# A change to a kernel

A Trainium2 kernel in raw Bass. Each change is traced through the code before it is run; then its result is given, and at the end why.

## The inputs

From the reference program:

~~~python
kernel_name = 'mk_gps_d1_gnn_r16_032e58'
~~~

The reference program's inputs, by name, type and shape:

~~~text
x: float32 [3125, 256]
src: int32 [103125]
dst: int32 [103125]
edge_type_8: int32 [103125]
L0_gnn_weights: float32 [3, 8, 256, 256]
L0_gnn_roots: float32 [3, 256, 256]
L0_gnn_biases: float32 [3, 256]
L0_mix_W_qkv: float32 [256, 384]
L0_mix_W_out: float32 [128, 256]
L0_mix_b_out: float32 [256]
L0_ffn_Wr: float32 [256, 8]
L0_ffn_br: float32 [8]
L0_ffn_ln_g: float32 [8, 256]
L0_ffn_ln_b: float32 [8, 256]
L0_ffn_W1: float32 [8, 256, 1024]
L0_ffn_b1: float32 [8, 1024]
L0_ffn_W2: float32 [8, 1024, 256]
L0_ffn_b2: float32 [8, 256]
~~~

## The kernel

This version passes the check below. Parts that the changes do not touch are left out, as marked.

~~~python
import concourse.bass as bass
from concourse import mybir
from collections import namedtuple
from contextlib import ExitStack
F32 = mybir.dt.float32
I32 = mybir.dt.int32
U32 = mybir.dt.uint32
ALU = mybir.AluOpType
ACT = mybir.ActivationFunctionType
AXX = mybir.AxisListType.X
P = 128
N_NODES, D = 3125, 256
KD = D // P
NT = -(-N_NODES // P)
NP = NT * P
LAST = N_NODES - (NT - 1) * P
TG = 5
NG = NT // TG
REL, LAYERS = 8, 3
EDGES = 103125
ETILES = -(-EDGES // P)
SPAN = 33
CH = 11
CPS = SPAN // CH
NSPAN = -(-ETILES // SPAN)
LAST_SPAN = ETILES - (NSPAN - 1) * SPAN
CHUNKS = -(-ETILES // CH)
# ... lines 28 to 31 left out
SLOTS_G = CPS * CH
WN = 16
WC = WN * REL
# ... lines 35 to 58 left out
EXP, HF = 8, 1024
HC = HF // P
TOPK = 2
SLOT_T = (TOPK * N_NODES + EXP * (P - 1)) // P
# ... lines 63 to 77 stand in the diff
IOTA = 512
def gps_layer(nc, x, src, dst, etype, gw, groots, gbias, wqkv, wout, bout,
              Wr, br, ln_g, ln_b, W1, b1, W2, b2, out):
    ctx = ExitStack()
    with ctx:
        ctx.enter_context(nc.allow_non_contiguous_dma(reason="short bias and window columns"))
        def sb(name, shape, dt=F32):
            return ctx.enter_context(nc.sbuf_tensor(name, shape, dt))
        rows_dram = [nc.dram_tensor(f"rows_dram{i}", (NP, D), F32).ap() for i in range(LAYERS)]
        xs_dram = nc.dram_tensor("xs_dram", (XS_T * P, D), F32).ap()
# ... lines 88 to 91 left out
        ones = sb("ones", [P, P])
        zcol = sb("zcol", [P, 1])
        iota_w = sb("iota_w", [P, IOTA])
# ... lines 95 to 97 left out
        mv2 = sb("mv2", [P, NT, 2])
# ... lines 99 to 111 left out
        tile_base = sb("tile_base", [P, EXP])[:, :]
        pending = sb("pending", [P, EXP])[:, :]
        arena = sb("arena", [P, ARENA])
        used = [0]
        def carve(n):
            a = arena[:, used[0]:used[0] + n]
            used[0] += n
            assert used[0] <= ARENA, used[0]
            return a
# ... lines 121 to 167 left out
        nkmax = carve(1)
# ... lines 169 to 177 stand in the diff
        pr = carve(NT * EXP).rearrange("p (t e) -> p t e", t=NT)
        top = carve(NT * 8).rearrange("p (t e) -> p t e", t=NT)
        rmax = carve(NT)
# ... lines 181 to 186 left out
        hitc = carve(TOPK * EXP).rearrange("p (c e) -> p c e", c=TOPK)
        prodc = carve(TOPK * EXP).rearrange("p (c e) -> p c e", c=TOPK)
        chosen = carve(EXP)
# ... lines 190 to 216 stand in the diff
        w1e = carve(KD * HF).rearrange("p (k n) -> p k n", k=KD)
        w2e = carve(HC * D).rearrange("p (q n) -> p q n", q=HC)
        b2e = [carve(D) for _ in range(2)]
        hTe = carve(HF).rearrange("p (q n) -> p q n", q=HC)
# ... lines 221 to 224 left out
        bank = [ctx.enter_context(nc.psum_tensor(f"bank{i}", [P, 512], F32)) for i in range(8)]
        EDGE_BANKS = (0, 1, 2)
        E_HID, E_OUT = 6, 5
        NODE_BANK, LAST_BANK, TURN_BANK, ROUTER_BANK = 3, 6, 4, 5
        PREP_BANKS, CTX_BANK, IOTA_BANK = (5, 6), 3, 7
# ... lines 230 to 243 left out
        S = {n: ctx.enter_context(nc.semaphore(n)) for n in names}
# ... lines 245 to 248 left out
        s_w2 = ctx.enter_context(nc.semaphore("w2_in"))
# ... lines 250 to 256 left out
        s_back = [ctx.enter_context(nc.semaphore(f"back_in{c}")) for c in range(4)]
        block = ctx.enter_context(nc.Block())
        def wait(eng, s, v):
            if isinstance(v, int) and v <= 0:
                return
            eng.wait_ge(S[s] if isinstance(s, str) else s, v)
# ... lines 263 to 276 left out
        def last_spans(eng, body):
# ... lines 278 to 282 left out
            body(Span(NSPAN - 2, PAIRS, 1))
            body(Span(NSPAN - 1, PAIRS, 0))
# ... lines 285 to 291 stand in the diff
            return isinstance(v, int) and v == n
        def is_last(s):
            return is_int(s.m, NSPAN - 1)
# ... lines 295 to 316 left out
        def _(sp):
# ... lines 318 to 357 left out
            def early_load(k, c):
# ... lines 359 to 362 left out
                wait(sp, "e_turned", s - 1)
                sp.wait_ge(S["scat_st"], 16 * TOPK * (k + FROM - 1))
                sp.dma_start(xs[c], slot_rows(xs_dram, t)).then_inc(s_xe[c], 16)
# ... lines 366 to 369 left out
                sp.dma_start(w2e, W2.rearrange("e (q p) n -> e p q n", p=P)[bass.ds(e, 1)].rearrange("o p q n -> p (o q) n")).then_inc(s_w2e, 16)
                wait(sp, "e_done", s - 1)
                sp.dma_start(b2e[c], b2[bass.ds(e, 1), :].to_broadcast([P, D])).then_inc(s_b2e[c], 16)
            def early_store(k, c):
                s = 2 * k + c
                wait_apart(sp, "e_done", s + 1)
                t = sp.value_load(slot_t[0:1, bass.ds(s, 1)], min_val=0, max_val=EXP * NT - 1)
                sp.dma_start(slot_rows(xs_dram, t), orow[c]).then_inc(s_ye[c], 16)
            early_load(0, 0)
            early_load(0, 1)
            early_store(0, 0)
            with sp.Fori(1, EARLY // 2) as k:
                early_load(k, 0)
# ... lines 383 to 393 stand in the diff
                    sp.dma_start(w1s[c][:, k, :], W1[bass.ds(e, 1), k * P:(k + 1) * P, :].rearrange("o p n -> p (o n)")).then_inc(s_w1[c], 16)
# ... lines 395 to 407 stand in the diff
                sp.dma_start(slot_rows(xs_dram, t), orow[c]).then_inc(s_ys[c], 16)
            def feed(i, c, first, last):
# ... lines 410 to 425 left out
            for c in range(2):
                sp.wait_ge(s_ye[c], 16 * (EARLY // 2))
                sp.wait_ge(s_ys[c], 16 * (TAIL // 2))
# ... lines 429 to 437 left out
        def _(pool):
# ... lines 439 to 445 left out
            nc.gpsimd.memset(ones[:, :], 1.0).then_inc(S["const"], 1)
# ... lines 447 to 460 left out
            for l in range(LAYERS):
                if l > 0:
                    pool.wait_ge(S["rows_st"], 16 * NT * l)
                def gather(slot):
# ... lines 465 to 478 stand in the diff
                    def span(s):
                        for a, n in chunks_of(s):
                            wait(pool, "ix_ready", CHUNKS * l + CPS * s.m + a + 1)
                            pool.nop(nofuse=True)
# ... lines 483 to 493 stand in the diff
                        pool.nop(nofuse=True)
                        for j in range(n):
                            gather(CH * h + j)
                    with pool.Fori(0, NT) as t:
                        first = (NT * l + t) * CHUNKS
                        with pool.Fori(0, CHUNKS // 2 - 1) as p:
                            chunk(first + 2 * p, 0, CH)
                            chunk(first + 2 * p + 1, 1, CH)
                        chunk(first + CHUNKS - 2, 0, CH)
# ... lines 503 to 509 stand in the diff
                pool.wait_ge(s_ys[c], 16 * (TAIL // 2))
            for g in range(NG):
                for c in range(TOPK):
                    b = (2 * g + c) % 4
                    if g >= 2:
                        pool.wait_ge(S["combined"], TOPK * TG * (g - 1))
                    for j in range(TG):
                        nc.gpsimd.indirect_dma_start(out=back[b][:, j, :], out_offset=None, in_=xs_dram,
                                                     in_offset=bass.IndirectOffsetOnAxis(ap=pos[:, g * TG + j, c:c + 1], axis=0)).then_inc(s_back[b], 16)
        @block.scalar
        def _(act):
# ... lines 521 to 578 left out
            def sigmoid(l, t):
# ... lines 580 to 583 left out
                nc.scalar.activation(hn, node_bank(t)[:, 0:D], ACT.Sigmoid).then_inc(S["hn_made"], 1)
# ... lines 585 to 588 left out
            def y_back(t):
                wait(act, "y_turned", t + 1)
                wait_apart(act, "router_mm", t)
                nc.scalar.copy(turned_y, bank[TURN_BANK][:, 0:D].rearrange("p (k n) -> p k n", k=KD)).then_inc(S["y_out"], 1)
            def early_gelu(s, h):
                e = act.value_load(slot_e[0:1, bass.ds(s, 1)], min_val=0, max_val=EXP - 1)
                if h == 0:
                    wait(act, "e_out", s)
                act.wait_ge(S["e_hid"], 2 * s + h + 1)
                for q in range(HC // 2):
# ... lines 599 to 605 stand in the diff
                else:
# ... lines 607 to 612 stand in the diff
                act.wait_ge(s_first[g], 16)
            act.wait_ge(S["agg_clean"], 1)
            for l in range(LAYERS):
                final = l == LAYERS - 1
# ... lines 617 to 619 left out
                with act.If(outside < 1):
                    def span(s):
# ... lines 622 to 628 left out
                        for u in range(tiles_of(s)):
# ... lines 630 to 655 left out
                            if u % CH == CH - 1 and not is_last(s):
                                a = u // CH
                                if not (is_int(s.m, NSPAN - 2) and a == 2):
                                    ring(l, s, a + CPS, a, LAST_CHUNK if is_int(s.m, NSPAN - 2) and a == 1 else CH)
                    (last_spans if final else spans)(act, span)
                    after_node(l, NT - 2)
# ... lines 662 to 668 stand in the diff
                            x_stage(t)
# ... lines 670 to 673 left out
                    def chunk(g, q, h, n):
                        wait(act, "tile_mm", g * ETILES + 1 + (0 if is_int(q, 0) else CH * (q - 1)))
# ... lines 676 to 702 left out
                    if final:
                        def early_pair(k):
                            for c in range(2):
                                for h in range(2):
# ... lines 707 to 714 stand in the diff
                    act.wait_ge(S["out_mm"], turn)
                for h in range(2):
                    act.wait_ge(S["hid_mm"], 2 * n + h + 1)
                    for q in range(HC // 2):
# ... lines 719 to 727 stand in the diff
        @block.vector
        def _(dve):
            chain = [0]
            def link(ins):
                chain[0] += 1
                ins.then_inc(S["chain_v"], 1)
                dve.wait_ge(S["chain_v"], chain[0])
# ... lines 735 to 744 left out
            nc.vector.scalar_tensor_tensor(out=e_loc, in0=e_typ, scalar=float(WN), in1=e_off, op0=ALU.mult, op1=ALU.add).then_inc(S["edges_made"], 1)
# ... lines 746 to 806 left out
            def mix_context():
# ... lines 808 to 811 left out
                for h in range(HEADS):
                    r = slice(h * DH, (h + 1) * DH)
                    last = nc.vector.tensor_copy(ctxT[r, r], bank[CTX_BANK][r, r])
                last.then_inc(S["ctx_out"], 1)
                dve.wait_ge(S["mctx_mm"], 1)
                nc.vector.tensor_scalar(mctx, bank[PREP_BANKS[1]][:, 0:D], krec, None, ALU.mult).then_inc(S["mctx_out"], 1)
# ... lines 818 to 823 left out
            def x2_node(t):
                wait(dve, "xn2_made", t)
                wait(dve, "hn_made", NT * (LAYERS - 1) + t + 1)
# ... lines 827 to 831 left out
            def y_node(t):
# ... lines 833 to 835 left out
                nc.vector.tensor_scalar(yrow, tile_of(xtok, t), mv[:, 0, 0:1], rstd[:, 0:1],
                                        ALU.subtract, ALU.mult).then_inc(S["y_made"], 1)
                wait(dve, "y_made", t + 1)
# ... lines 839 to 849 stand in the diff
                wait_apart(dve, "route_step", 8 * t + n)
            def route(t):
# ... lines 852 to 859 left out
                if is_int(t, NT - 1):
                    link(nc.vector.tensor_tensor(chosen, hitc[:, 0, :], hitc[:, 1, :], ALU.add))
# ... lines 862 to 868 stand in the diff
                route_step(t, 6, nc.vector.tensor_tensor(before, counts[:, 0:EXP], row_base, ALU.add))
                route_step(t, 7, nc.vector.tensor_tensor(prodc, hitc, before.unsqueeze(1).to_broadcast([P, TOPK, EXP]), ALU.mult))
                route_step(t, 8, nc.vector.tensor_reduce(out=spos, in_=prodc, op=ALU.add, axis=AXX))
# ... lines 872 to 879 stand in the diff
                wait_apart(dve, "routed", t + 1)
# ... lines 881 to 883 left out
            def pick_slot(s):
                pick_step(s, 1, nc.vector.max(picked, pending))
                pick_step(s, 2, nc.vector.max_index(pickedi, picked, pending))
                nc.vector.tensor_copy(slot_e[:, bass.ds(s, 1)], pickedi[:, 0:1])
                pick_step(s, 3, nc.vector.tensor_copy(pickedf, pickedi))
                pick_step(s, 4, nc.vector.tensor_scalar(pick, iota_w[:, 0:EXP], pickedf[:, 0:1], None, ALU.is_equal))
                pick_step(s, 5, nc.vector.tensor_tensor(pickt, pick, tile_base, ALU.mult))
                pick_step(s, 6, nc.vector.tensor_reduce(out=picktf, in_=pickt, op=ALU.add, axis=AXX))
                nc.vector.tensor_copy(slot_t[:, bass.ds(s, 1)], picktf)
# ... lines 893 to 898 stand in the diff
                wait(dve, "e_hid", 2 * s - 2)
                dve.wait_ge(S["e_turned"], s + 1)
                for j in range(KD):
# ... lines 902 to 920 stand in the diff
                    k = (PAIRS + 1) * l + (t - 1) // 2 + 1 if isinstance(t, int) else (PAIRS + 1) * l + odd[0] + 1
# ... lines 922 to 927 left out
            def clean(l, t, at):
                wait(dve, "node_mm", NT * l + t + 1)
                if l == LAYERS - 1 and isinstance(t, int) and t >= NT - 2:
                    nc.vector.memset(zsig[:, 0:1], 0.0).then_inc(S["agg_zero"], 1)
# ... lines 932 to 938 left out
            for l in range(LAYERS):
                final = l == LAYERS - 1
# ... lines 941 to 944 left out
                with dve.If(outside < 1):
# ... lines 946 to 952 left out
                    def span(s):
# ... lines 954 to 961 left out
                        for a, tiles in chunks_of(s):
                            _, wins = nc.values_load_multi_w_load_instructions(
                                win_row[0:1, bass.ds(SPAN * s.m + CH * a, tiles)], engines=(dve.engine,), min_val=0, max_val=RING - 1,
                                skip_runtime_bounds_check_because="masked when they were made")
                            for j in range(tiles):
# ... lines 967 to 977 left out
                                if not is_first(s):
                                    if final and u == X2:
                                        x2_node(t)
# ... lines 981 to 992 stand in the diff
                                            pick_slot(2 * picks(s) + c)
                                if final and early(s) is not None:
                                    for c in range(2):
# ... lines 996 to 1002 stand in the diff
                                    mix_key(u - KEYS)
# ... lines 1004 to 1010 left out
# ... lines 1011 to 1025 stand in the diff
                    if l == 0:
# ... lines 1027 to 1035 left out
                    nc.vector.memset(gbase[:, 1:2], float(IOTA)).then_inc(S["gen_base"], 1)
                    def general(t):
                        g = NT * l + t
                        wait_apart(dve, "gen_base", (NT + 2) * l + t + 2)
                        with dve.Fori(0, ETILES) as n:
# ... lines 1041 to 1043 left out
                            nc.vector.tensor_tensor(gcol, code[:, bass.ds(n, 1)].to_broadcast([P, 2]), gbase, ALU.subtract).then_inc(S["gen_col"], 1)
                            dve.wait_ge(S["gen_col"], g * ETILES + n + 1)
                            dve.nop(nofuse=True)
# ... lines 1047 to 1053 stand in the diff
                    with dve.Fori(1, NT - 1) as t:
                        general(t)
# ... lines 1056 to 1090 stand in the diff
                link(nc.vector.reciprocal(rrec, rsum))
                link(nc.vector.tensor_tensor(pr, pr, bc(rrec), ALU.mult))
                for t in range(NT):
                    last = nc.vector.max(top[:, t, :], pr[:, t, :])
                link(last)
                link(nc.vector.tensor_tensor(rsum, top[:, :, 0], top[:, :, 1], ALU.add))
                link(nc.vector.reciprocal(rrec, rsum))
                link(nc.vector.tensor_tensor(top[:, :, 0:2], top[:, :, 0:2], rrec.unsqueeze(2).to_broadcast([P, NT, 2]), ALU.mult))
# ... lines 1099 to 1107 left out
            def slot(i, more):
                for c in range(2):
# ... lines 1110 to 1112 left out
                    e = dve.value_load(tail_e[0:1, bass.ds(s, 1)], min_val=0, max_val=EXP - 1)
# ... lines 1114 to 1127 stand in the diff
            for g in range(NG):
                for c in range(TOPK):
# ... lines 1130 to 1133 left out
                    for j in range(TG):
                        t = g * TG + j
                        nc.vector.scalar_tensor_tensor(out=xtok[:, t, :], in0=back[b][:, j, :], scalar=top[:, t, c:c + 1],
                                                       in1=xtok[:, t, :], op0=ALU.mult, op1=ALU.add).then_inc(S["combined"], 1)
        @block.tensor
        def _(pe):
# ... lines 1140 to 1148 left out
            nc.tensor.matmul(bank[6][:, 0:1], ones[:, :], e_viol[:, 0:1], start=True, stop=True).then_inc(S["viol_sum"], 1)
            pe.wait_ge(S["edge_back"], 6)
            pe.wait_ge(S["flag_set"], 1)
            def turn(b, rows, signal):
# ... lines 1153 to 1217 left out
            def y_turn(t, e=None):
                wait(pe, "y_out", t)
                if e is not None:
                    wait(pe, "e_back", e)
                wait_apart(pe, "y_made", t + 1)
                turn(TURN_BANK, yrow, "y_turned")
            def router(t, e=None):
                wait(pe, "sel_back", t)
                if e is not None:
                    wait(pe, "e_done", e)
                wait_apart(pe, "y_out", t + 1)
                o = bank[ROUTER_BANK][:, 0:EXP]
                for k in range(KD):
                    nc.tensor.matmul(o, turned_y[:, k, :], wr_sb[:, k, :], start=k == 0, stop=False)
                nc.tensor.matmul(o, ones[0:1, :], br_sb[0:1, :], start=False, stop=True).then_inc(S["router_mm"], 1)
            def dealt(t):
                wait_apart(pe, "sel_made", t + 1)
                o = bank[ROUTER_BANK]
                nc.tensor.matmul(o[:, 2 * EXP:3 * EXP], tri[:, :], chosen, start=True, stop=True).then_inc(S["sel_mm"], 1)
                nc.tensor.matmul(o[:, 3 * EXP:4 * EXP], ones[:, :], chosen, start=True, stop=True).then_inc(S["sel_mm"], 1)
            def early_turn(k, c, y):
                s = 2 * k + c
                pe.wait_ge(s_xe[c], 16 * (k + 1))
                wait(pe, "e_back", s)
                wait_apart(pe, "y_out", y)
                turn(TURN_BANK, xs[c], "e_turned")
            def early_hidden(k, c, h):
                s = 2 * k + c
                if h == 0:
                    pe.wait_ge(s_w1e, 16 * KD * (s + 1))
                    wait(pe, "e_back", s + 1)
                wait_apart(pe, "e_act", 2 * s + h)
                for q in range(HC // 2):
                    for j in range(KD):
# ... lines 1252 to 1272 stand in the diff
                    node_piece(l, t, p, 0, general)
            pe.wait_ge(S["gb_in"], 16)
            pe.wait_ge(S["mixw_in"], 48)
            for l in range(LAYERS):
                final = l == LAYERS - 1
# ... lines 1278 to 1281 left out
                with pe.If(outside < 1):
                    def span(s):
                        t = s.m - 1
                        pieces = LAST_PIECES if is_last(s) else PIECES
                        for a, tiles in chunks_of(s):
                            for j in range(tiles):
# ... lines 1288 to 1309 left out
                                if final and early(s) is not None:
                                    for c in range(2):
                                        at = places(s)[c]
                                        if u == at["turn"]:
                                            early_turn(early(s), c, s.m - 1)
                                        for h in range(2):
# ... lines 1316 to 1322 stand in the diff
                                    qkv(s.m)
# ... lines 1324 to 1327 left out
                        if l == 1 and is_first(s):
# ... lines 1329 to 1344 stand in the diff
                        def prep(t):
# ... lines 1346 to 1354 left out
                    def general(t):
                        g = NT * l + t
                        wait(pe, "stage_full", KD * g)
# ... lines 1358 to 1361 left out
                        def tile(slot, n, turn):
                            pe.wait_ge(s_gath[slot], 16 * (fills(slot) * g + turn + 1))
# ... lines 1364 to 1386 left out
                    if final:
                        def early_pair(k):
                            for c in range(2):
# ... lines 1390 to 1396 stand in the diff
                pe.wait_ge(s_xs[c], 16 * load)
                turn(0, xs[c], "xs_turned")
            def hidden(n, c, load):
                pe.wait_ge(S["xs_back"], n + 1)
                pe.wait_ge(s_w1[c], 32 * load)
                for q in range(HC):
                    o = bank[1 + 2 * c + q // 4][:, q % 4 * P:(q % 4 + 1) * P]
                    for k in range(KD):
                        m = nc.tensor.matmul(o, w1s[c][:, k, q * P:(q + 1) * P], xsT[c][:, k, :], start=k == 0, stop=k == KD - 1)
                    if q % 4 == 3:
                        m.then_inc(S["hid_mm"], 1)
            def outer(s, c, e):
                wait(pe, "out_back", s - 1)
                for q in range(HC):
                    if q % 4 == 0:
                        wait_apart(pe, "hid_act", 2 * s + q // 4 + 1)
# ... lines 1413 to 1437 stand in the diff
def kernel(**inputs):
# ... lines 1439 to 1452 left out
~~~

## The check

Each version is built for the chip and then run in the instruction-level simulator with its race detector on. The run must end, and the outputs must be finite and agree with the reference within bounds. A version can fail by a data race, a semaphore race, a deadlock, NaN or inf, wrong values, a read of memory that it has not written, or a refusal by the build. The simulator fills memory that was never written with NaN and refuses most reads of bytes that still belong to an earlier tile. The race detector takes semaphore waits and drains, with what follows from them, as order. Queue order serves between TensorE's matmuls and transposes, except in the row-tile case below; on another engine it does not order a compute instruction's write after an earlier compute instruction's read, whatever the distance. It also counts as data races, when nothing orders them, two engines on one PSUM bank and 32-partition quadrant, reads included; two matmuls from different row tiles of one tiling mode into one bank and quadrant; and two Pool instructions in which different Q7 cores both read or both write the same 16 partitions, the cores being counted from each operand's start partition. A wait on an engine's compute instruction covers its earlier compute instructions. Most reads of SBUF or PSUM bytes last written under another tensor's name are refused, padding included.

## Change 1, to the kernel above

~~~diff
--- before.py
+++ after.py
@@ -63,15 +63,15 @@
 FROM = 6
 EARLY = 2 * (NSPAN - 1 - FROM)
 TAIL = SLOT_T - EARLY
-TB = TAIL // 2
+KNOWN = 2
 PAD_T = EXP * NT + TAIL + 1
 XS_T = PAD_T + 4
 ZERO_T = XS_T // NT
-assert TAIL % 2 == 0 and TB % 2 == 0 and XS_T == ZERO_T * NT
+assert TAIL % 2 == 0 and XS_T == ZERO_T * NT
 RT, RT_MM, RT_POS = 2, 4, 6
 PICK = (9, 12)
 PLACE = (dict(turn=0, scale=1, h0=3, h1=7, out=16, bias=18), dict(turn=17, scale=19, h0=21, h1=24, out=28, bias=30))
-LAST_PLACE = (dict(turn=0, scale=1, h0=2, h1=5, out=8, bias=9), dict(turn=3, scale=4, h0=9, h1=11, out=13, bias=13))
+LAST_PLACE = (dict(turn=0, scale=1, h0=2, h1=5, out=8, bias=9), dict(turn=-1, scale=-1, h0=-1, h1=-1, out=-1, bias=-1))
 EPS = 1e-5
 ARENA = 38300
 FFW = 3 * EXP + 2
@@ -169,9 +169,10 @@
         ksum = carve(1)
         krec = carve(1)
         used[0] = 0
+        w1s = [carve(KD * HF).rearrange("p (k n) -> p k n", k=KD) for _ in range(2)]
         w2q = [carve(EXP * D) for _ in range(HC)]
         b2_all = carve(EXP * D)
-        w1s = [carve(KD * HF).rearrange("p (k n) -> p k n", k=KD) for _ in range(2)]
+        assert 2 * KD * HF + HC // 2 * EXP * D <= SLOTS_G * (D + WC)
         assert used[0] <= mark
         used[0] = mark
         lg = carve(NT * EXP).rearrange("p (t e) -> p t e", t=NT)
@@ -190,27 +191,27 @@
         counts = carve(2 * EXP)
         before = carve(EXP)
         spos = carve(TOPK)
-        posc = carve(TOPK).bitcast(I32)
+        posc = [carve(TOPK).bitcast(I32) for _ in range(2)]
         picked = carve(8)
         pickedi = carve(8).bitcast(U32)
         pickedf = carve(8)
         pick = carve(EXP)
         pickt = carve(EXP)
         picktf = carve(1)
-        slot_e = carve(EARLY).bitcast(I32)
-        slot_t = carve(EARLY).bitcast(I32)
+        slot_e = carve(SLOT_T).bitcast(I32)
+        slot_t = carve(SLOT_T).bitcast(I32)
+        tail_e, tail_t = slot_e[:, EARLY:SLOT_T], slot_t[:, EARLY:SLOT_T]
+        REST_T = TAIL - KNOWN
         cnt_i = carve(EXP).bitcast(I32)
         ntl = carve(EXP)
         tend = carve(EXP)
-        past = carve(TAIL * EXP).rearrange("p (s e) -> p s e", s=TAIL)
-        tail_e = carve(TAIL).bitcast(I32)
-        tail_ef = carve(TAIL)
-        tail_t = carve(TAIL).bitcast(I32)
-        tail_tf = carve(TAIL)
-        zsig = carve(2)
+        past = carve(REST_T * EXP).rearrange("p (s e) -> p s e", s=REST_T)
+        rest_ef = carve(REST_T)
+        rest_tf = carve(REST_T)
+        zsig = carve(3)
         yrow = carve(D)
         turned_y = carve(KD * P).rearrange("p (k n) -> p k n", k=KD)
-        xn2 = carve(D)
+        xn2 = [carve(D) for _ in range(2)]
         xs = [carve(D) for _ in range(2)]
         orow = [carve(D) for _ in range(2)]
         xsT = [carve(D).rearrange("p (k n) -> p k n", k=KD) for _ in range(2)]
@@ -285,7 +286,7 @@
         def early(s):
             return None if isinstance(s.m, int) and s.m <= FROM else s.m - FROM - 1
         def picks(s):
-            return None if isinstance(s.m, int) and (s.m < FROM or s.m == NSPAN - 1) else s.m - FROM
+            return None if isinstance(s.m, int) and s.m < FROM else s.m - FROM
         def places(s):
             return LAST_PLACE if is_last(s) else PLACE
         def is_int(v, n):
@@ -383,11 +384,6 @@
                 early_store(k - 1, 1)
                 early_load(k, 1)
                 early_store(k, 0)
-            sp.wait_ge(S["low_free"], 1)
-            for q in range(HC):
-                sp.dma_start(w2q[q].rearrange("p (e n) -> p e n", e=EXP), W2.rearrange("e (q p) n -> q p e n", p=P)[q]).then_inc(s_w2, 16)
-            sp.dma_start(b2_all, b2.rearrange("(o e) n -> o (e n)", o=1).to_broadcast([P, EXP * D])).then_inc(S["b2_in"], 16)
-            early_store(EARLY // 2 - 1, 1)
             def load_weights(s, c):
                 e = sp.value_load(tail_e[0:1, bass.ds(s, 1)], min_val=0, max_val=EXP - 1)
                 for k in range(KD):
@@ -395,13 +391,25 @@
             def load_rows(s, c):
                 t = sp.value_load(tail_t[0:1, bass.ds(s, 1)], min_val=0, max_val=PAD_T - 1)
                 sp.dma_start(xs[c], slot_rows(xs_dram, t)).then_inc(s_xs[c], 16)
+            def second_weights(q):
+                sp.dma_start(w2q[q].rearrange("p (e n) -> p e n", e=EXP), W2.rearrange("e (q p) n -> q p e n", p=P)[q]).then_inc(s_w2, 16)
+            sp.wait_ge(S["picked"], EARLY + KNOWN)
+            sp.wait_ge(S["low_free"], 1)
+            for c in range(KNOWN):
+                load_weights(c, c)
+            for q in range(HC // 2):
+                second_weights(q)
+            sp.wait_ge(S["scat_st"], 16 * TOPK * (NT - 2))
+            sp.wait_ge(S["e_turned"], EARLY)
+            for c in range(KNOWN):
+                load_rows(c, c)
+            sp.wait_ge(S["low_free"], 2)
+            for q in range(HC // 2, HC):
+                second_weights(q)
+            sp.dma_start(b2_all, b2.rearrange("(o e) n -> o (e n)", o=1).to_broadcast([P, EXP * D])).then_inc(S["b2_in"], 16)
+            early_store(EARLY // 2 - 1, 1)
             sp.wait_ge(S["slots_made"], 1)
-            sp.wait_ge(S["e_turned"], EARLY)
-            for c in range(2):
-                load_weights(c, c)
             sp.wait_ge(S["scat_st"], 16 * TOPK * NT)
-            for c in range(2):
-                load_rows(c, c)
             def store_rows(s, c):
                 sp.wait_ge(S["out_back"], s + 1)
                 t = sp.value_load(tail_t[0:1, bass.ds(s, 1)], min_val=0, max_val=PAD_T - 1)
@@ -465,14 +473,14 @@
                     nc.gpsimd.indirect_dma_start(
                         out=gath[:, slot, :], out_offset=None, in_=rows_dram[l],
                         in_offset=bass.IndirectOffsetOnAxis(ap=idx_ring[:, slot:slot + 1], axis=0)).then_inc(s_gath[slot], 16)
-                def scatter(t):
+                def scatter(t, b):
                     if is_int(t, 0):
                         pool.wait_ge(S["zero_st"], 16 * NT)
                     wait(pool, "xn2_made", t + 1)
                     wait_apart(pool, "routed", t + 1)
                     for c in range(TOPK):
-                        nc.gpsimd.indirect_dma_start(out=xs_dram, out_offset=bass.IndirectOffsetOnAxis(ap=posc[:, c:c + 1], axis=0),
-                                                     in_=xn2, in_offset=None).then_inc(S["scat_st"], 16)
+                        nc.gpsimd.indirect_dma_start(out=xs_dram, out_offset=bass.IndirectOffsetOnAxis(ap=posc[b][:, c:c + 1], axis=0),
+                                                     in_=xn2[b], in_offset=None).then_inc(S["scat_st"], 16)
                 final = l == LAYERS - 1
                 outside = pool.value_load(flag[0:1, 0:1], min_val=0, max_val=1)
                 with pool.If(outside < 1):
@@ -483,11 +491,11 @@
                             for j in range(n):
                                 gather(CH * a + j)
                         if final and not (is_int(s.m, 0) or is_int(s.m, 1)):
-                            scatter(s.m - 2)
+                            scatter(s.m - 2, s.par)
                     (last_spans if final else spans)(pool, span)
                     if final:
-                        scatter(NT - 2)
-                        scatter(NT - 1)
+                        scatter(NT - 2, NT % 2)
+                        scatter(NT - 1, 1 - NT % 2)
                 with pool.Else():
                     def chunk(q, h, n):
                         wait(pool, "ix_ready", q + 1)
@@ -503,7 +511,7 @@
                         chunk(first + CHUNKS - 1, 1, LAST_CHUNK)
                         if final:
                             pool.wait_ge(S["zero_st"], 16 * NT)
-                            scatter(t)
+                            scatter(t, 0)
                 pool.nop(nofuse=True)
             for c in range(2):
                 pool.wait_ge(s_ye[c], 16 * (EARLY // 2))
@@ -599,7 +607,7 @@
                     m = nc.scalar.activation(hTe[:, h * HC // 2 + q, :], bank[E_HID][:, q * P:(q + 1) * P], ACT.Gelu,
                                              bias=b1c[:, bass.ds(e, 1), h * HC // 2 + q])
                 m.then_inc(S["e_act"], 1)
-            def after_node(l, t):
+            def after_node(l, t, late=False):
                 if l < LAYERS - 1:
                     hidden_rows(l, t)
                     turned_back(l, t)
@@ -607,6 +615,9 @@
                     sigmoid(l, t)
                     deviation(t, 0)
                     deviation(t, 1)
+                    if late:
+                        for h in range(2):
+                            early_gelu(EARLY - 1, h)
                     y_back(t)
             act.wait_ge(S["flag_set"], 1)
             for g in range(NG):
@@ -662,7 +673,7 @@
                     if l == 1:
                         q_stage(NT - 2)
                         q_stage(NT - 1)
-                    after_node(l, NT - 1)
+                    after_node(l, NT - 1, final)
                 with act.Else():
                     if l == 0:
                         def prep(t):
@@ -707,8 +718,7 @@
                                     early_gelu(2 * k + c, h)
                         steps(act, EARLY // 2, early_pair)
                 act.nop(nofuse=True)
-            act.wait_ge(S["router_in"], 1)
-            nc.scalar.activation(pr, lg, ACT.Exp).then_inc(S["router_exp"], 1)
+            act.wait_ge(S["picked"], EARLY + KNOWN)
             def gelu(n, c, turn):
                 e = act.value_load(tail_e[0:1, bass.ds(n, 1)], min_val=0, max_val=EXP - 1)
                 if turn is not None:
@@ -719,9 +729,11 @@
                         m = nc.scalar.activation(hTq[c][:, h * HC // 2 + q, :], bank[1 + 2 * c + h][:, q * P:(q + 1) * P], ACT.Gelu,
                                                  bias=b1c[:, bass.ds(e, 1), h * HC // 2 + q])
                     m.then_inc(S["hid_act"], 1)
+            gelu(0, 0, None)
+            act.wait_ge(S["router_in"], 1)
+            nc.scalar.activation(pr, lg, ACT.Exp).then_inc(S["router_exp"], 1)
+            gelu(1, 1, None)
             act.wait_ge(S["slots_made"], 1)
-            gelu(0, 0, None)
-            gelu(1, 1, None)
             with act.Fori(1, TAIL // 2) as i:
                 for c in range(2):
                     gelu(2 * i + c, c, 2 * i + c - 1)
@@ -839,11 +851,11 @@
                 norm_step(t, 4, nc.vector.bn_stats(stats[:, 1, :], yrow))
                 norm_step(t, 5, nc.vector.bn_aggr(mv2[:, 0, :], stats[:, 1, :]))
                 nc.vector.tensor_scalar(mv2[:, 0, 1:2], mv2[:, 0, 1:2], EPS, None, ALU.add).then_inc(S["x2_var"], 1)
-            def xn2_node(t):
+            def xn2_node(t, b, free):
                 wait(dve, "x2_sd", 2 * t + 2)
                 norm_step(t, 6, nc.vector.reciprocal(rstd2[:, 0:1], rstd2[:, 0:1]))
-                wait(dve, "scat_st", 16 * TOPK * t)
-                nc.vector.tensor_scalar(xn2, yrow, mv2[:, 0, 0:1],
+                wait(dve, "scat_st", 16 * TOPK * free)
+                nc.vector.tensor_scalar(xn2[b], yrow, mv2[:, 0, 0:1],
                                         rstd2[:, 0:1], ALU.subtract, ALU.mult).then_inc(S["xn2_made"], 1)
             def route_step(t, n, ins):
                 ins.then_inc(S["route_step"], 1)
@@ -862,7 +874,7 @@
                     nc.vector.tensor_scalar(chosen, chosen, node_in[:, NT - 1:NT], None, ALU.mult).then_inc(S["sel_made"], 1)
                 else:
                     nc.vector.tensor_tensor(chosen, hitc[:, 0, :], hitc[:, 1, :], ALU.add).then_inc(S["sel_made"], 1)
-            def route_pos(t):
+            def route_pos(t, b, free):
                 wait(dve, "sel_mm", 2 * t + 2)
                 nc.vector.tensor_copy(counts, bank[ROUTER_BANK][:, 2 * EXP:4 * EXP]).then_inc(S["sel_back"], 1)
                 wait_apart(dve, "sel_back", t + 1)
@@ -872,8 +884,8 @@
                 if is_int(t, NT - 1):
                     link(nc.vector.tensor_scalar(spos, spos, node_in[:, NT - 1:NT], None, ALU.mult))
                     link(nc.vector.tensor_tensor(spos, spos, pad_pos[:, :, NT - 1], ALU.add))
-                wait(dve, "scat_st", 16 * TOPK * t)
-                nc.vector.tensor_copy(posc, spos)
+                wait(dve, "scat_st", 16 * TOPK * free)
+                nc.vector.tensor_copy(posc[b], spos)
                 nc.vector.tensor_copy(pos[:, bass.ds(t, 1), :].rearrange("p o c -> p (o c)"), spos)
                 nc.vector.tensor_tensor(row_base, row_base, counts[:, EXP:2 * EXP], ALU.add)
                 nc.vector.tensor_tensor(pending, pending, counts[:, EXP:2 * EXP], ALU.add).then_inc(S["routed"], 1)
@@ -893,6 +905,7 @@
                 nc.vector.tensor_tensor(tile_base, tile_base, pick, ALU.add)
                 nc.vector.scalar_tensor_tensor(out=pending, in0=pick, scalar=float(-P), in1=pending, op0=ALU.mult, op1=ALU.add).then_inc(S["picked"], 1)
                 wait_apart(dve, "picked", s + 1)
+            early_o = bank[E_OUT][:, D:2 * D]
             def early_scale(k, c):
                 s = 2 * k + c
                 e = dve.value_load(slot_e[0:1, bass.ds(s, 1)], min_val=0, max_val=EXP - 1)
@@ -902,19 +915,21 @@
                     m = nc.vector.tensor_scalar(xsT[c][:, j, :], bank[TURN_BANK][:, j * P:(j + 1) * P], gcols[:, bass.ds(e, 1), j],
                                                 bcols[:, bass.ds(e, 1), j], ALU.mult, ALU.add)
                 m.then_inc(S["e_back"], 1)
-            def early_bias(k, c):
+            def early_bias(k, c, o):
                 s = 2 * k + c
                 wait(dve, s_ye[c], 16 * k)
                 dve.wait_ge(s_b2e[c], 16 * (k + 1))
                 dve.wait_ge(S["e_out"], s + 1)
-                nc.vector.tensor_tensor(orow[c], bank[E_OUT][:, D:2 * D], b2e[c], ALU.add).then_inc(S["e_done"], 1)
-            def after_node(l, t):
+                nc.vector.tensor_tensor(orow[c], o, b2e[c], ALU.add).then_inc(S["e_done"], 1)
+            def after_node(l, t, b, free, late=False):
                 if l == LAYERS - 1:
                     x2_node(t)
                     y_node(t)
-                    xn2_node(t)
+                    xn2_node(t, b, free)
                     route(t)
-                    route_pos(t)
+                    if late:
+                        early_bias(EARLY // 2 - 1, 1, bank[EDGE_BANKS[2]][:, 0:D])
+                    route_pos(t, b, free)
             def whole(l, t, odd, n):
                 wait(dve, "tile_add", n)
                 if odd:
@@ -981,12 +996,12 @@
                                     if final and u == YN:
                                         y_node(t)
                                     if final and u == XN2:
-                                        xn2_node(t)
+                                        xn2_node(t, 1 - s.par, t - 1)
                                 if final and not (is_first(s) or is_int(s.m, 1)):
                                     if u == RT:
                                         route(s.m - 2)
                                     if u == RT_POS:
-                                        route_pos(s.m - 2)
+                                        route_pos(s.m - 2, s.par, s.m - 3)
                                 if final and picks(s) is not None:
                                     for c in range(2):
                                         if u == PICK[c]:
@@ -996,7 +1011,7 @@
                                         if u == places(s)[c]["scale"]:
                                             early_scale(early(s), c)
                                         if u == places(s)[c]["bias"]:
-                                            early_bias(early(s), c)
+                                            early_bias(early(s), c, early_o)
                                 if l == 0 and u == PREP["bias"]:
                                     bias_in(s.m)
                                 if l == 1 and is_first(s) and 0 <= u - KEYS < NT:
@@ -1011,15 +1026,19 @@
                     (last_spans if final else spans)(dve, span)
                     dve.wait_ge(S["tile_add"], ETILES * (l + 1))
                     nc.vector.memset(zcol[:, :], 0.0).then_inc(S["node_ready"], 1)
+                    if final:
+                        nc.vector.memset(zsig[:, 1:2], 0.0).then_inc(S["low_free"], 1)
                     clean(l, NT - 2, P)
-                    after_node(l, NT - 2)
+                    after_node(l, NT - 2, NT % 2, NT - 3)
+                    if final:
+                        early_scale(EARLY // 2 - 1, 1)
                     clean(l, NT - 1, 0)
                     if final:
-                        nc.vector.memset(zsig[:, 1:2], 0.0).then_inc(S["low_free"], 1)
+                        nc.vector.memset(zsig[:, 2:3], 0.0).then_inc(S["low_free"], 1)
                     if l == 1:
                         mix_node(NT - 2)
                         mix_node(NT - 1)
-                    after_node(l, NT - 1)
+                    after_node(l, NT - 1, 1 - NT % 2, NT - 2, final)
                 links_fast = chain[0]
                 with dve.Else():
                     chain[0] = links
@@ -1047,7 +1066,7 @@
                             nc.vector.tensor_scalar(ghot[:, 0:IOTA], iota_w[:, :], gcol[:, 0:1], None, ALU.is_equal)
                             nc.vector.tensor_scalar(ghot[:, IOTA:2 * IOTA], iota_w[:, :], gcol[:, 1:2], None, ALU.is_equal).then_inc(S["hot_ready"], 1)
                         nc.vector.tensor_scalar(gbase, gbase, float(TC), None, ALU.add).then_inc(S["gen_base"], 1)
-                        after_node(l, t)
+                        after_node(l, t, 0, t)
                         if l == 1:
                             mix_node(t)
                     general(0)
@@ -1056,35 +1075,19 @@
                     general(NT - 1)
                     if final:
                         nc.vector.memset(zsig[:, 1:2], 0.0).then_inc(S["low_free"], 1)
+                        nc.vector.memset(zsig[:, 2:3], 0.0).then_inc(S["low_free"], 1)
                         def early_pair(k):
                             for c in range(2):
                                 pick_slot(2 * k + c)
                             for c in range(2):
                                 early_scale(k, c)
-                                early_bias(k, c)
+                                early_bias(k, c, early_o)
                         steps(dve, EARLY // 2, early_pair)
+                        for c in range(KNOWN):
+                            pick_slot(EARLY + c)
                     links_general = chain[0]
                     chain[0] = links_fast
                     assert links_general == links_fast, (links_general, links_fast)
-            link(nc.vector.tensor_scalar(cnt_i, pending, float(P - 1), None, ALU.add))
-            link(nc.vector.tensor_scalar(cnt_i, cnt_i, 7, None, ALU.arith_shift_right))
-            link(nc.vector.tensor_copy(ntl, cnt_i))
-            link(nc.vector.tensor_tensor_scan(tend, ones[:, 0:EXP], ntl, 0.0, ALU.mult, ALU.add))
-            nc.vector.tensor_tensor(tile_base, tile_base, tend, ALU.subtract)
-            link(nc.vector.tensor_tensor(past, iota_w[:, 0:TAIL].unsqueeze(2).to_broadcast([P, TAIL, EXP]),
-                                         tend.unsqueeze(1).to_broadcast([P, TAIL, EXP]), ALU.is_ge))
-            nc.vector.tensor_reduce(out=tail_ef, in_=past, op=ALU.add, axis=AXX)
-            link(nc.vector.tensor_tensor(tile_base, tile_base, ntl, ALU.add))
-            link(nc.vector.tensor_scalar(tail_ef, tail_ef, float(EXP - 1), None, ALU.min))
-            nc.vector.tensor_copy(tail_e, tail_ef)
-            link(nc.vector.tensor_tensor(past, iota_w[:, 0:EXP].unsqueeze(1).to_broadcast([P, TAIL, EXP]),
-                                         tail_ef.unsqueeze(2).to_broadcast([P, TAIL, EXP]), ALU.is_equal))
-            link(nc.vector.tensor_tensor(past, past, tile_base.unsqueeze(1).to_broadcast([P, TAIL, EXP]), ALU.mult))
-            link(nc.vector.tensor_reduce(out=tail_tf, in_=past, op=ALU.add, axis=AXX))
-            nc.vector.tensor_tensor(tail_t, tail_tf, iota_w[:, 0:TAIL], ALU.add).then_inc(S["slots_made"], 1)
-            bc = lambda a: a.unsqueeze(2).to_broadcast([P, NT, EXP])
-            link(nc.vector.tensor_reduce(out=rmax, in_=lg, op=ALU.max, axis=AXX))
-            nc.vector.tensor_tensor(lg, lg, bc(rmax), ALU.subtract).then_inc(S["router_in"], 1)
             def gates():
                 dve.wait_ge(S["router_exp"], 1)
                 link(nc.vector.tensor_reduce(out=rsum, in_=pr, op=ALU.add, axis=AXX))
@@ -1114,14 +1117,32 @@
                     dve.wait_ge(S["out_mm"], s + 1)
                     wait(dve, s_ys[c], i * 16)
                     nc.vector.tensor_tensor(orow[c], bank[5 + c][:, 0:D], b2_all[:, bass.ds(e * D, D)], ALU.add).then_inc(S["out_back"], 1)
-            dve.wait_ge(S["slots_made"], 1)
             scaled_rows(0, 0)
             scaled_rows(1, 1)
-            gates()
+            link(nc.vector.tensor_scalar(cnt_i, pending, float(P - 1), None, ALU.add))
+            link(nc.vector.tensor_scalar(cnt_i, cnt_i, 7, None, ALU.arith_shift_right))
+            link(nc.vector.tensor_copy(ntl, cnt_i))
+            link(nc.vector.tensor_tensor_scan(tend, ones[:, 0:EXP], ntl, 0.0, ALU.mult, ALU.add))
+            nc.vector.tensor_tensor(tile_base, tile_base, tend, ALU.subtract)
+            link(nc.vector.tensor_tensor(past, iota_w[:, 0:REST_T].unsqueeze(2).to_broadcast([P, REST_T, EXP]),
+                                         tend.unsqueeze(1).to_broadcast([P, REST_T, EXP]), ALU.is_ge))
+            nc.vector.tensor_reduce(out=rest_ef, in_=past, op=ALU.add, axis=AXX)
+            link(nc.vector.tensor_tensor(tile_base, tile_base, ntl, ALU.add))
+            link(nc.vector.tensor_scalar(rest_ef, rest_ef, float(EXP - 1), None, ALU.min))
+            nc.vector.tensor_copy(tail_e[:, KNOWN:TAIL], rest_ef)
+            link(nc.vector.tensor_tensor(past, iota_w[:, 0:EXP].unsqueeze(1).to_broadcast([P, REST_T, EXP]),
+                                         rest_ef.unsqueeze(2).to_broadcast([P, REST_T, EXP]), ALU.is_equal))
+            link(nc.vector.tensor_tensor(past, past, tile_base.unsqueeze(1).to_broadcast([P, REST_T, EXP]), ALU.mult))
+            link(nc.vector.tensor_reduce(out=rest_tf, in_=past, op=ALU.add, axis=AXX))
+            nc.vector.tensor_tensor(tail_t[:, KNOWN:TAIL], rest_tf, iota_w[:, 0:REST_T], ALU.add).then_inc(S["slots_made"], 1)
+            bc = lambda a: a.unsqueeze(2).to_broadcast([P, NT, EXP])
+            link(nc.vector.tensor_reduce(out=rmax, in_=lg, op=ALU.max, axis=AXX))
+            nc.vector.tensor_tensor(lg, lg, bc(rmax), ALU.subtract).then_inc(S["router_in"], 1)
             dve.wait_ge(S["b2_in"], 16)
             for c in range(2):
                 dve.wait_ge(s_ye[c], 16 * (EARLY // 2))
             slot(0, True)
+            gates()
             with dve.Fori(1, TAIL // 2 - 1) as i:
                 slot(i, True)
             slot(TAIL // 2 - 1, False)
@@ -1252,21 +1273,22 @@
                         m = nc.tensor.matmul(bank[E_HID][:, q * P:(q + 1) * P], w1e[:, j, (h * HC // 2 + q) * P:(h * HC // 2 + q + 1) * P],
                                              xsT[c][:, j, :], start=j == 0, stop=j == KD - 1)
                 m.then_inc(S["e_hid"], 1)
-            def early_out(k, c, dealt_out):
+            early_o = bank[E_OUT][:, D:2 * D]
+            def early_out(k, c, dealt_out, o):
                 s = 2 * k + c
                 wait(pe, "sel_back", dealt_out)
                 pe.wait_ge(s_w2e, 16 * (s + 1))
                 wait(pe, "e_done", s)
                 wait_apart(pe, "e_act", 2 * s + 2)
                 for q in range(HC):
-                    m = nc.tensor.matmul(bank[E_OUT][:, D:2 * D], hTe[:, q, :], w2e[:, q, :], start=q == 0, stop=q == HC - 1)
+                    m = nc.tensor.matmul(o, hTe[:, q, :], w2e[:, q, :], start=q == 0, stop=q == HC - 1)
                 m.then_inc(S["e_out"], 1)
             def after_node(l, t):
                 if l < LAYERS - 1:
                     h_turn(l, t)
                 else:
-                    y_turn(t, EARLY if is_int(t, NT - 2) else None)
-                    router(t, EARLY if is_int(t, NT - 2) else None)
+                    y_turn(t)
+                    router(t)
                     dealt(t)
             def whole_node(l, t, general):
                 for p in range(len(PIECE_CALLS)):
@@ -1316,7 +1338,7 @@
                                             if u == at[f"h{h}"]:
                                                 early_hidden(early(s), c, h)
                                         if u == at["out"]:
-                                            early_out(early(s), c, s.m - 1)
+                                            early_out(early(s), c, s.m - 1, early_o)
                                 if l == 0 and u == PREP["turn"]:
                                     x_turn(s.m)
                                 if l == 0 and u == PREP["qkv"]:
@@ -1329,16 +1351,28 @@
                             mix_context()
                     (last_spans if final else spans)(pe, span)
                     if final:
-                        pe.wait_ge(S["e_act"], 2 * EARLY)
+                        k = EARLY // 2 - 1
+                        pe.wait_ge(S["e_act"], 4 * k + 2)
                         whole_node(l, NT - 1, False)
-                        after_node(l, NT - 2)
+                        y_turn(NT - 2, EARLY - 1)
+                        router(NT - 2, EARLY - 1)
+                        dealt(NT - 2)
+                        early_turn(k, 1, NT - 1)
+                        pe.wait_ge(S["hn_made"], NT * LAYERS)
+                        for h in range(2):
+                            early_hidden(k, 1, h)
+                        y_turn(NT - 1, EARLY)
+                        router(NT - 1)
+                        early_out(k, 1, NT - 1, bank[EDGE_BANKS[2]][:, 0:D])
+                        dealt(NT - 1)
                     else:
                         after_node(l, NT - 2)
                         whole_node(l, NT - 1, False)
                     if l == 1:
                         mix_node(NT - 2)
                         mix_node(NT - 1)
-                    after_node(l, NT - 1)
+                    if not final:
+                        after_node(l, NT - 1)
                 with pe.Else():
                     if l == 0:
                         pe.nop(nofuse=True).then_inc(S["tile_mm"], 1)
@@ -1390,7 +1424,7 @@
                                 early_turn(k, c, NT)
                                 for h in range(2):
                                     early_hidden(k, c, h)
-                                early_out(k, c, NT)
+                                early_out(k, c, NT, early_o)
                         steps(pe, EARLY // 2, early_pair)
             def turn_rows(n, c, load):
                 wait(pe, "xs_back", n)
@@ -1413,25 +1447,35 @@
                     m = nc.tensor.matmul(bank[5 + c][:, 0:D], hTq[c][:, q, :], w2q[q][:, bass.ds(e * D, D)],
                                          start=q == 0, stop=q == HC - 1)
                 m.then_inc(S["out_mm"], 1)
-            def slots(i, last):
+            def experts_of(first, n):
                 _, experts = nc.values_load_multi_w_load_instructions(
-                    tail_e[0:1, bass.ds(TB * i, TB)], engines=(pe.engine,), min_val=0, max_val=EXP - 1,
+                    tail_e[0:1, first:first + n], engines=(pe.engine,), min_val=0, max_val=EXP - 1,
                     skip_runtime_bounds_check_because="clamped when they were made")
-                for j in range(TB):
-                    s, c = TB * i + j, j % 2
-                    if not (last and j == TB - 1):
-                        hidden(s + 1, 1 - c, TB // 2 * i + (j + 1) // 2 + 1)
-                    if not (last and j >= TB - 2):
-                        turn_rows(s + 2, c, TB // 2 * i + (j + 2) // 2 + 1)
-                    outer(s, c, experts[j])
+                return experts
+            def slots(first, n):
+                experts = experts_of(first, n)
+                for s in range(first, first + n):
+                    if s + 1 < TAIL:
+                        hidden(s + 1, (s + 1) % 2, (s + 1) // 2 + 1)
+                    if s + 2 < TAIL:
+                        turn_rows(s + 2, s % 2, (s + 2) // 2 + 1)
+                    outer(s, s % 2, experts[s - first])
+            pe.wait_ge(S["sel_back"], NT)
+            pe.wait_ge(S["e_done"], EARLY)
+            known = experts_of(0, KNOWN)
+            for c in range(KNOWN):
+                turn_rows(c, c, 1)
+            for c in range(KNOWN):
+                hidden(c, c, 1)
+            pe.wait_ge(s_w2, 16 * HC)
+            for c in range(KNOWN):
+                outer(c, c, known[c])
             pe.wait_ge(S["slots_made"], 1)
-            pe.wait_ge(S["e_done"], EARLY)
-            turn_rows(0, 0, 1)
-            turn_rows(1, 1, 1)
-            hidden(0, 0, 1)
-            pe.wait_ge(s_w2, 16 * HC)
-            slots(0, False)
-            slots(1, True)
+            for c in range(KNOWN):
+                turn_rows(KNOWN + c, c, 2)
+            hidden(KNOWN, 0, 2)
+            slots(KNOWN, TAIL // 2 - KNOWN)
+            slots(TAIL // 2, TAIL - TAIL // 2)
 _INS = ["x", "src", "dst", "edge_type_8", "L0_gnn_weights", "L0_gnn_roots", "L0_gnn_biases", "L0_mix_W_qkv",
         "L0_mix_W_out", "L0_mix_b_out", "L0_ffn_Wr", "L0_ffn_br", "L0_ffn_ln_g", "L0_ffn_ln_b",
         "L0_ffn_W1", "L0_ffn_b1", "L0_ffn_W2", "L0_ffn_b2"]
~~~

### Trace

1. The hunks in order.
- Constants: `TB` goes and `KNOWN = 2` comes. `LAST_PLACE[1]` becomes all -1.
- Arena: `w1s` moves below `w2q`. `posc` and `xn2` become pairs. `slot_e`/`slot_t` grow to `SLOT_T`, with `tail_e`/`tail_t` as slices. `past` shrinks to `REST_T`, and `zsig` has three columns.
- `picks` now includes the last span.
- SP: weights and rows of two known tail slots are loaded early, behind `picked`, `low_free` 1, `scat_st` and `e_turned`.
- Pool: `scatter(t, b)` reads `posc[b]` and `xn2[b]`.
- ACT: a late `early_gelu(EARLY - 1, h)`. The first two tail gelus surround the router exp.
- DVE: `xn2_node` and `route_pos` take `b` and `free`. There is a late scale, and a late bias that uses bank 2. Slot arithmetic moves behind `scaled_rows`.
- PE: early slot 35 is interleaved with nodes 23 and 24. The tail is rebuilt with `known` first.

2. Constants. NT = 25, ETILES = 806, NSPAN = 25, the last span has 14 tiles, SLOT_T = 56, EARLY = 36, TAIL = 20, REST_T = 18. XS_T = 221 + 4 = 225 = 9 * 25, so that assert holds. The new arena assert gives 2 * 2 * 1024 + 4 * 2048 = 12288 against 33 * (256 + 128) = 12672, and holds. The low region keeps its total, since the same pieces are carved in another order. The upper part grows by 2 + 40 - 16 - 44 + 1 + 256 = 239 columns. The full total cannot be formed, because many carves are left out.

3. Can slot 37 be picked with a full tile? Picks run for spans 6 to 24, giving 2 * 18 + 1 = 37 as the last index, at u = 9 and 12, both below 14. In span 24 `route_pos(22)` has run at u = 6, so 23 * 256 = 5888 rows are counted. Before pick 37, 37 * 128 = 4736 are gone and 1152 remain, above 8 * 127 = 1016. Some expert therefore has at least 128. Closed by count. `load_rows` waits for `scat_st` 32 * 23, which intends exactly scatters 0 to 22.

4. Which buffer does each scatter read? `Span(NSPAN - 2, PAIRS, 1)` has par 1 and `Span(NSPAN - 1, PAIRS, 0)` has par 0. In span 23, `xn2_node(22, 1 - s.par, 21)` writes `xn2[0]`, and span 24's `scatter(22, s.par)` reads `xn2[0]`. `route_pos(22, 0, 21)` writes `posc[0]`. Node 23 uses `NT % 2` = 1 on both engines, and node 24 uses 0. The buffer indices agree.

5. Are two scatters now allowed in flight on one semaphore? Every scatter issues two indirect DMAs, each `.then_inc(S["scat_st"], 16)`. Before the change, `xn2_node(t)` waited for `scat_st` 32 * t ahead of `xn2_made`, and `route_pos(t)` did so ahead of `routed`. Scatter t waits for both, so it was issued only after scatters 0 to t - 1 had landed. Each multiple of 32 then had one possible set of increments.

6. The same after the change, middle trip t = 10.
- In span 11, `xn2_node(10, b, 9)` waits for 32 * 9 = 288. In span 12, `route_pos(10, b, 9)` waits for 288 again and then raises `routed` to 11.
- Scatter 9 may have been issued by then: its own conditions are `xn2_made` 10 and `routed` 10, raised in span 11 at the latest.
- Issued scatters 0 to 9 can bring 320. The value 288 is meant to say that scatters 0 to 8 landed.
- Scatter 9 itself was released behind waits for 32 * 8 = 256 only, so scatter 8 may still be in flight beside it. Some of scatter 9's increments can fill the place of scatter 8's missing ones.

7. Does another wait close this? Pool's `scatter` waits only for `xn2_made`, `routed` and, at t = 0, `zero_st`. The printed gather path waits for `ix_ready`, with no `scat_st`. DVE's remaining printed path to `routed` goes through `route` and `sel_mm`, which do not wait for a scatter. SP's `early_load` waits for `scat_st`, but for 32 * (k + 5). At k = 4 that is 288, and it is now the same ambiguous count. It cannot order scatter 8 before scatter 9 either. Queue order on Pool does not help: the Trainium skill's DMA page says that a DMA's semaphore counts up to 16 independent engine completions, that two DMAs in flight on one semaphore let the later one's increments fill the earlier one's count, and that one semaphore per in-flight slot is needed. `s_gath[slot]`, `s_xe[c]`, `s_ye[c]` and `s_back[b]` are per slot, while `scat_st` stayed single.

8. First and last trips. For t = 0 and 1, `free` is -1 and 0, so no wait is made. For t = 2, `wait(dve, "scat_st", 32)` intends scatter 0. At the end, `sp.wait_ge(S["scat_st"], 16 * TOPK * (NT - 2))` asks for 736 while scatter 23 may already be adding. Its final wait for 800 is a whole total and is unambiguous. The consequence is that `xn2[b]` and `posc[b]` may be rewritten while the older scatter still reads them, and `xs` may be loaded before its rows land.

9. PE's late slot: `e_act` 4 * 17 + 2 = 70 covers slots 0 to 34. Then `early_turn(17, 1, 24)` needs `e_back` 35 and `y_out` 24. DVE's `early_scale(17, 1)` follows `after_node(NT - 2, ...)`, and ACT's two late gelus precede `y_back(24)`. PE issues the hidden matmuls before `y_turn(24, 36)`. No cycle shows. Bank 2 for the late output comes after `hn_made` 75 and DVE's last tile work, so its edge readers are past.

10. The low region: `low_free` 1 follows `tile_add` for all tiles and releases `w1s` and four `w2q`, 12288 columns, inside the 12672 of the assert. `low_free` 2 follows `clean(l, NT - 1, 0)` and releases the rest. Whether every lower reader is done rests partly on left-out lines. On the fallback path both increments come together.

11. The tail: `slots(2, 8)` and `slots(10, 10)` cover slots 2 to 19. `hidden` for slot s + 1 stops at 19, and `turn_rows` for s + 2 likewise. `known` reads `tail_e[0:1, 0:2]`, written by picks 36 and 37, and `e_done` 36 comes after them. The counts agree.

12. Weighing: the structure, space asserts and counts hold. The double-buffered scatter keeps one DMA semaphore with partial thresholds, so waits for 32 * (t - 1) and SP's waits can be met by increments of either of two scatters in flight. It is met before the tail is reached. The data races on `xn2` and `posc` follow from the same ambiguity. The forecast is a semaphore race on `scat_st`.

Verdict before the run: it fails with a semaphore race (chance of passing: 10 in 100).

### Result

The version failed with a semaphore race.

~~~text
SemaphoreRace: Pool (I-3629) increments semaphore 180:scat_st from 736 to 752 and is not ordered after SP (I-481)'s wait for it >= 736, which can be met by Pool (I-3620) (incremented it to 720), Pool (I-3623) (incremented it to 736) and also by Pool (I-3623) (incremented it to 736) and this update: on hardware the wait may pass after either.
~~~

## Trying a fix

Steps 5 to 8 found this fault. SP's wait for 736 counts scatters 0 to 22: Pool I-3620 and I-3623 are scatter 22's two DMAs, raising `scat_st` to 720 and 736, and I-3629 is scatter 23's first. Ordering successive scatters inside `scatter` mends every partial wait, DVE's included.

~~~diff
--- before.py
+++ after.py
@@ -479,4 +479,5 @@
                     wait(pool, "xn2_made", t + 1)
                     wait_apart(pool, "routed", t + 1)
+                    wait_apart(pool, "scat_st", 16 * TOPK * t)
                     for c in range(TOPK):
                         nc.gpsimd.indirect_dma_start(out=xs_dram, out_offset=bass.IndirectOffsetOnAxis(ap=posc[b][:, c:c + 1], axis=0),
~~~

Before scatter t, Pool now waits for exactly the 32 * t that scatters 0 to t - 1 supply. Each later increment is therefore ordered after those counted by SP or DVE, while both buffers and the early tail stay. The awaited DMAs are already issued, so no cycle should arise, and no space is added. The risks are the left-out body of `wait_apart`, a zero threshold at t = 0, and a data race in the rebuilt tail or low arena that this message hid. Chance of passing: 77 in 100.

The patched version passed the check.

The run confirms that ordering the scatters closes the race, and it showed no second fault; the patched version was not run on a chip. The patch cures the fault and keeps both buffers, but gives up two scatters in flight together. One semaphore per buffer would keep that overlap. The fallback path likely needs another mend: PE reads `tail_e` in `experts_of(0, KNOWN)` with no printed wait for `picked`.

## Why change 1 failed

A partial count names its transfers only if each uncounted increment comes after the wait or after the counted increments. The race detector states that rule; the Trainium skill's DMA page gives the same hazard for two DMAs in flight on one semaphore. Before the change, the waits for 32 * t ahead of `xn2_made` and `routed` protected these lines. A chip can be harmed (not run): SP may load `xs` before its rows land, or DVE may rewrite `xn2[b]` or `posc[b]` too soon.

The trace in hindsight. The forecast was right, and steps 5 and 8 decided it; step 8 named the very wait reported. Steps 6 and 7 are wrong about the middle trip. Scatter 9 needs `routed` 10, which `route_pos(9, ...)` raises in span 11 at u = 6. At u = 1 of that span `early_scale(4, 0)` waits for `e_turned` 9. PE raises that only after SP's load for k = 4, which SP issues behind `scat_st` 288. Scatter 9 is thus issued only after scatters 0 to 8 have landed, and SP's wait for 288 is exact. The same chain orders scatters 5 to 22, each after all earlier ones, so step 12's claim about SP's waits holds only for the 736 wait. The chain ends before scatter 23: the last early loads wait for 32 * 22 = 704, so scatters 22 and 23 can be in flight together. One sentence fails beyond the fast path. Step 11 says that `e_done` 36 comes after picks 36 and 37, but in DVE's `Else` branch `pick_slot(EARLY + c)` follows `steps(dve, EARLY // 2, early_pair)`, so `e_done` reaches 36 before those picks. The message does not concern this, and the patch does not change it. The message names only the 736 wait and does not confirm an earlier place. Step 10 rested partly on left-out lines, and step 2 could not form the arena total. The patched version passed with both left as they were, which settles these doubts for this check only.

To carry over. When a change double-buffers the source of DMAs that share one completion semaphore, check that no later DMA can add to the count before the DMAs counted by a partial wait have landed; otherwise that total no longer names which transfers landed.
